# A change to a kernel

A Trainium2 kernel in raw Bass. Each change is traced through the code before it is run; then its result is given, and at the end why.

## The inputs

From the reference program:

~~~python
kernel_name = 'mk_gnn_preln_d4_gnn_r16_e433c6'
~~~

The reference program's inputs, by name, type and shape:

~~~text
x: float32 [6250, 32]
src: int32 [106250]
dst: int32 [106250]
edge_weight: float32 [106250]
L0_gnn_Wq: float32 [32, 32]
L0_gnn_Wk: float32 [32, 32]
L0_gnn_Wv: float32 [32, 32]
L0_gnn_Wo: float32 [32, 32]
L1_gnn_W1: float32 [32, 64]
L1_gnn_b1: float32 [64]
L1_gnn_g1w: float32 [64]
L1_gnn_g1b: float32 [64]
L1_gnn_g1a: float32 [64]
L1_gnn_W2: float32 [64, 64]
L1_gnn_b2: float32 [64]
L1_gnn_g2w: float32 [64]
L1_gnn_g2b: float32 [64]
L1_gnn_g2a: float32 [64]
L1_gnn_W3: float32 [64, 64]
L1_gnn_b3: float32 [64]
L1_gnn_g3w: float32 [64]
L1_gnn_g3b: float32 [64]
L1_gnn_g3a: float32 [64]
L1_gnn_W4: float32 [64, 64]
L1_gnn_b4: float32 [64]
L1_gnn_g4w: float32 [64]
L1_gnn_g4b: float32 [64]
L1_gnn_g4a: float32 [64]
L1_gnn_W5: float32 [64, 32]
L1_gnn_b5: float32 [32]
L1_gnn_g5w: float32 [32]
L1_gnn_g5b: float32 [32]
L1_gnn_g5a: float32 [32]
L2_gnn_W_fc: float32 [64, 32]
L2_gnn_W_attn: float32 [1, 128]
L2_gnn_W_encK: float32 [64, 64]
L2_gnn_b_encK: float32 [64]
L2_gnn_W_p1: float32 [64, 64]
L2_gnn_b_p1: float32 [64]
L2_gnn_W_p2: float32 [64, 64]
L2_gnn_b_p2: float32 [64]
L2_gnn_K_w0: float32 [64, 64]
L2_gnn_K_b0: float32 [64]
L2_gnn_K_w1: float32 [64, 64]
L2_gnn_K_b1: float32 [64]
L2_gnn_K_w2: float32 [64, 64]
L2_gnn_K_b2: float32 [64]
L2_gnn_U_w0: float32 [64, 64]
L2_gnn_U_b0: float32 [64]
L2_gnn_U_w1: float32 [64, 64]
L2_gnn_U_b1: float32 [64]
L2_gnn_U_w2: float32 [64, 64]
L2_gnn_U_b2: float32 [64]
L2_gnn_D: float32 [32, 32]
L3_gnn_W: float32 [64, 32]
L3_gnn_b: float32 [32]
~~~

## The kernel

This version passes the check below. Parts that the changes do not touch are left out, as marked.

~~~python
# ... lines 1 to 4 stand in the diff
ALU, ACT, AX = mybir.AluOpType, mybir.ActivationFunctionType, mybir.AxisListType
P = 128
N = 6250
NT = 50
NR = P * NT
NS = 49
ALIAS = NS * P
E = 106250
J = 832
EP = P * J
# ... lines 15 to 24 left out
HALF, QUARTER = NR // 2, NR // 4
# ... lines 26 to 44 left out
    at, out = 0, {}
    for k, (name, _, _, rows, cols) in enumerate(weight_plan()):
# ... lines 47 to 54 left out
    at, out = 0, {}
# ... lines 56 to 60 left out
def build(nc, x_in, src_in, dst_in, src_t_in, w_in, weights_in, vectors_in, out):
    ctx = ExitStack()
    with ctx:
# ... lines 64 to 69 left out
        S = Semaphores()
# ... lines 71 to 98 left out
        rden = sb("rden", [P, NT])
        a_src = sb("a_src", [P, NT])
        a_dst = sb("a_dst", [P, NT])
        shift_dst = sb("shift_dst", [P, NT])
# ... lines 103 to 106 left out
        joined = sb("joined", [P, P])
# ... lines 108 to 130 left out
        OD, OS = Order("d", 0), Order("s", 1)
        all_equal = sb("all_equal", [P, P])
        alias_i = sb("alias_i", [P, 1], I32)
        keys = dram("keys_d", (P, J))
# ... lines 135 to 144 left out
        def nodes(buf, f):
            return buf[:, 0:NT * f].rearrange("p (t f) -> p t f", f=f)
        def scalars(i):
            return small[:, i * NT:(i + 1) * NT]
        def over(col, f):
            return col.unsqueeze(2).broadcast_to([P, col.shape[1], f])
# ... lines 151 to 156 left out
        def turned(buf, f, at=0):
            return buf[:, at * CJ:(at + f) * CJ].rearrange("p (f j) -> p j f", f=f)
        def by_feature(buf, f, at=0):
# ... lines 160 to 164 left out
        def ready(dve, name):
            dve.drain()
            dve.sem_inc(S["made" if name in MADE else name], 1)
        def await_shown(engine, name):
            engine.wait_ge(S["shown"], SHOWN.index(name) + 1)
        def await_made(engine, name):
            engine.wait_ge(S["made"], MADE.index(name) + 1)
        R = {f: dram(f"runs{f}", (EP + 1 + P, f)) for f in (32, 41, 96)}
# ... lines 173 to 180 left out
        BEFORE = [t for t in range(NT) if t * 21 % NT < 21]
# ... lines 182 to 187 left out
        X = [region(4096 + b * 1024, 1024) for b in range(2)]
        XP = region(6144, 1024)
        M = region(7168, 1312)
        T = region(8480, 736)
# ... lines 192 to 214 left out
        part, part_i = region(30400, NT), region(30450, NT).bitcast(I32)
        SHIFT, CORNER = region(24000, P), region(24128, P)
        HOT_HALF = [region(0, HALF), region(32100, HALF)]
# ... lines 218 to 229 left out
        SEARCH = [region(at, J) for at in (32100, 32932, 33764, 34596, 25664, 26496)]
        SEARCHES = len(SEARCH)
# ... lines 232 to 252 left out
        OTHER = {"attend": [region(32100, HALF), region(37092, HALF)], "back": [region(16000, HALF), region(37092, HALF)]}
        NUM = {"attend": [region(40292, HALF)] * 2, "back": OTHER["back"]}
# ... lines 255 to 259 left out
        RING = [region(b * HALF, HALF) for b in range(3)] + [region(27250, HALF), region(40292, HALF)]
# ... lines 261 to 264 left out
        UNITS = {n: [region(at + b * QUARTER, QUARTER).bitcast(F16) for b in range(4)] for n, at in UNIT_AT.items()}
        HOT_PART = {"hsum": region(6400, HALF), "mean": region(14464, HALF)}
        PIECES = {"dh1": region(21248, 2400).bitcast(BF16).rearrange("p (t f) -> p t f", f=96)}
        for n, at in (("hsum", 16000), ("mean", 17664)):
# ... lines 269 to 283 left out
        WD = region(31744, P)
        UT = region(41188, 2048)
        UDR = [region(37092 + b * 1024, 1024) for b in range(2)]
# ... lines 287 to 292 stand in the diff
        DJ = J // 4
        DX = [region(at, DJ * 32) for at in (13312, 32100, 0, 6656)]
        DMASK = ps[:, 0:J]
# ... lines 296 to 299 left out
        EXPS = ps[:, 2304:2304 + HEADS * CJ]
        IOTA_S, COUNTING = ps[:, 2432:2560], ps[:, 2560:2560 + NT]
        IOTA = bank[7][:, 0:P]
# ... lines 303 to 309 stand in the diff
        TURN = {n: k for k, n in enumerate(PASSES)}
        FREE = {n: TURN[n] * (IT + 1) for n in TURN}
        SCANNED = {n: TURN[n] * (2 * IT + 1) for n in TURN}
        PREPARED = {n: TURN[n] * 2 * IT for n in TURN}
        LOADS = {"scores": 16, "umlp": 32, "dsum": 16}
        LOADED = {"scores": 0, "umlp": 16 * IT, "dsum": 48 * IT}
        CREDIT = 16
        STORED = {n: CREDIT + TURN[n] * 16 * IT for n in TURN}
# ... lines 318 to 323 left out
        ORDINAL = {n: k for k, (n, _, _) in enumerate(PRODUCTS)}
        DEPTH = {n: d for n, d, _ in PRODUCTS}
        WIDTH = {n: w for n, _, w in PRODUCTS}
# ... lines 327 to 330 left out
        for name, _, _ in PRODUCTS:
# ... lines 332 to 335 left out
        STEPS = [("W1", 8), ("nm2", PAIRED), ("nm3", PAIRED), ("nm4", PAIRED), ("nm5", PAIRED), ("x2", 4),
                 ("attend1", 4), ("attend0", 4),
                 ("K0", 8), ("K1", 8), ("K2", 8), ("KW", 7), ("H", 7), ("dK", 8), ("dK2", 8), ("dK1", 8), ("GK", 4),
                 ("dhf", 1), ("back0", 4), ("back1", 4), ("mean", 4)]
# ... lines 340 to 344 left out
        for layer in range(1, 6):
            TAKES[f"gcn{layer}"] = []
            for t in range(NS + 1):
                TAKES[f"gcn{layer}"].append((t % TILES, taken[t % TILES]))
                taken[t % TILES] += 1
        reads_of = lambda k: 2 if k % NT in BEFORE else 1
        BACK_READS = sum(reads_of(k) for k in range(2 * NT))
        PHASES = {"attend": (1, 0), "back": (0, 1)}
        HEIGHT = {"attend": NS, "back": NT}
        HALVES, halves = {}, [0] * 3
        for name, n in (("attend", 2 * NS), ("ahead", 2 * len(BEFORE))):
            HALVES[name] = []
            for k in range(n):
                HALVES[name].append((k % 3, halves[k % 3]))
# ... lines 359 to 366 stand in the diff
            todo = [(i, h, t, 1) for i, h in enumerate((1, 0)) for t in range(NS)]
            if name == "dh1":
                todo = [(q, q, t, 2) for q in range(4) for t in range(0, NT, 2)]
            for k, (i, which, t, n) in enumerate(todo):
                UNIT_TAKES[name].append((i, which, t, n, k % 4, units[k % 4]))
# ... lines 372 to 407 left out
        def product_dve(dve, name, take_out, cols_out):
            k, per = FIRST[name], P // DEPTH[name]
            for i, (g, n) in enumerate(batches(name)):
                dve.wait_ge(S["product"], k + i + 1)
                got = psO[(k + i) % 2][:, 0:n * per * cols_out].rearrange("p (t f) -> p t f", f=cols_out)
                end = min((g + n) * per, NT)
                take_out(slice(g * per, end), got[:, 0:end - g * per, :]).then_inc(S["product_taken"], 1)
        def plain(dst):
            return lambda t, got: nc.vector.tensor_copy(dst[:, t, :], got)
        def fetch(pool, dst, table, index):
            return pool.indirect_dma_start(dst, None, table, bass.IndirectOffsetOnAxis(ap=index, axis=0))
        def put(pool, table, index, source):
            return pool.indirect_dma_start(table, bass.IndirectOffsetOnAxis(ap=index, axis=0), source, None)
        def joins_dve(dve, o, first, last, bank_of):
# ... lines 422 to 426 left out
            dve.tensor_scalar(joined[:], ident[:], last, None, ALU.mult).then_inc(S["order_diag"], 1)
# ... lines 428 to 438 left out
        def joins_pe(pe, o, bank_of):
            pe.wait_ge(S["order_diag"], o.n + 1)
            pe.matmul(bank_of[:, 0:P], ones[:], joined[:], start=True, stop=True).then_inc(S["order_last_row"], 1)
        def runs_dve(dve, o):
            dve.tensor_tensor(o.count[:], o.upto[:], o.before[:], ALU.subtract).then_inc(S["order_upto"], 1)
# ... lines 444 to 455 left out
            dve.tensor_scalar(o.end[:], a, float(ZERO_ROW), None, ALU.add)
            dve.tensor_tensor(o.start[:], b, spares, ALU.add).then_inc(S["order_built"], 1)
            dve.drain()
        def join_rows_dve(dve, o):
# ... lines 460 to 463 left out
            dve.tensor_scalar(o.ends[:, 5:6], o.ends[:, 6:7], -1.0, spare, ALU.add, ALU.subtract)
# ... lines 465 to 467 left out
            dve.tensor_scalar(o.join[:], o.ends[:, 5:6], spare, None, ALU.add).then_inc(S["order_joined"], 1)
            dve.drain()
        def parts_dve(dve, o, key):
# ... lines 471 to 479 left out
            dve.tensor_copy(part_i[:], part[:]).then_inc(S["order_part"], 1)
        def parts_pe(pe):
            await_made(pe, "parts_compared")
            for t in range(NT):
                last = pe.matmul(bank[5][:, t:t + 1], PART_LE[:, t * P:(t + 1) * P], ones_bf[:, 0:1], start=True, stop=True,
                                 skip_group_check=True)
# ... lines 486 to 492 stand in the diff
            dve.scalar_tensor_tensor(o.upto[:], part[:], float(J), o.upto[:], ALU.mult, ALU.add)
            dve.tensor_scalar(SHIFT, digits[:], -1.0, part_id[:], ALU.add, ALU.is_equal)
# ... lines 495 to 506 left out
        def search_pool(pool, o):
            pool.wait_ge(S["order_keys"], 16)
            pool.wait_ge(S["order_part"], 1)
# ... lines 510 to 516 stand in the diff
        def keys_sp(sp, o):
            await_made(sp, "order_key")
            sp.dma_start(keys, key).then_inc(S["order_keys"], 16)
            sp.wait_ge(S["order_keys"], 16)
            sp.dma_start(o.ends[1:P, 0:1], keys[0:P - 1, J - 1:J], allow_slow_non_contiguous=True).then_inc(S["ends_read"], 16)
            sp.dma_start(o.ends[0:P - 1, 1:2], keys[1:P, 0:1], allow_slow_non_contiguous=True).then_inc(S["ends_read"], 16)
            sp.dma_start(o.ends[0:P - 1, 2:3], keys[1:P, J - 1:J], allow_slow_non_contiguous=True).then_inc(S["ends_read"], 16)
# ... lines 524 to 536 left out
        def finish_act(act, name, it, b, f, table, scanned, to):
            act.wait_ge(S["scanned"], it * 2 + (SCANNED[name] + b + 2))
            act.copy(rows(to, f), turned(scanned, f))
            act.drain()
            act.dma_start(chunk(table, it, b), rows(to, f)).then_inc(S[f"stored{b}"], 16)
        def scan(dve, mask, buf, f, kept, at=0, to=None, wide=32, goes_on=None):
            to = buf if to is None else to
# ... lines 544 to 546 left out
            for a in range(0, f, wide):
                n = min(f - a, wide)
                piece = slice((at + a) * CJ, (at + a + n) * CJ)
                dve.tensor_tensor_scan(to[:, piece], mask[:, 0:n * CJ], buf[:, piece], 0.0, ALU.mult, ALU.add)
            dve.drain()
            return dve.tensor_copy(kept[:, at:at + f], by_feature(to, f, at)[:, :, CJ - 1])
# ... lines 553 to 563 left out
        def carried_dve(dve, name):
            for b in range(2):
                dve.wait_ge(S[f"stored{b}"], STORED[name] + 16 * IT)
            dve.sem_inc(S["carried"], 1)
        def ends_dve(dve, name, f, crossing):
            n = TURN[name]
            dve.wait_ge(S["crossed"], n + 1)
            dve.wait_ge(S["join_read"], 16 * (n + 1))
# ... lines 572 to 577 stand in the diff
            pe.wait_ge(S["carried"], TURN[name] + 1)
            pe.matmul(crossing[:, 0:f], o.equal[:], carry[:, 0:f], start=True, stop=True).then_inc(S["crossed"], 1)
        def ends_pool(pool, name, o, f, to):
            n = TURN[name]
            pool.wait_ge(S["carried"], n + 1)
            pool.wait_ge(S["order_joined"], o.n + 1)
            fetch(pool, joined[:, 0:f], R[f], o.join[:]).then_inc(S["join_read"], 16)
            pool.wait_ge(S["join"], n + 1)
            put(pool, R[f], o.join[:], joined[:, 0:f]).then_inc(S["joined"], 16)
            pool.wait_ge(S["joined"], 16 * (n + 1))
            for t in range(NT):
                fetch(pool, to[:, t * f:(t + 1) * f], R[f], o.end[:, t:t + 1]).then_inc(S["ends"], 16)
        def tiles_sp(sp, name):
            for t, (b, n) in enumerate(TAKES[name]):
# ... lines 592 to 600 left out
        def paired_pe(pe, layer, f, i):
            name, to = f"nm{layer}", paired_bank(layer)
            pe.wait_ge(S["fm_taken"], STEP[name] + i)
            for r in range(4 * i, min(4 * i + 4, PAIRS)):
                last = pe.matmul(to[:, r % 4 * 2 * f:r % 4 * 2 * f + 2 * f], FM[:, r * P:(r + 1) * P], BLOCK[layer],
                                 start=True, stop=True, skip_group_check=True)
            last.then_inc(S["fm_made"], 1)
        def paired_dve(dve, layer, f):
            own = OWN[:, 0:NT * f].rearrange("p (h t f) -> p t h f", h=2, f=f)
            scale = dis[:].rearrange("p (h t) -> p t h", h=2)
            for i in range(PAIRED):
                n = min(4, PAIRS - 4 * i)
                at = slice(4 * i, 4 * i + n)
                got = paired_bank(layer)[:, 0:n * 2 * f].rearrange("p (t h f) -> p t h f", h=2, f=f)
                dve.wait_ge(S["fm_made"], STEP[f"nm{layer}"] + i + 1)
                dve.tensor_tensor(own[:, at], got, scale[:, at].unsqueeze(3).broadcast_to([P, n, 2, f]), ALU.mult).then_inc(S["fm_taken"], 1)
# ... lines 617 to 694 left out
        def to_nodes_pe(pe, name, source, rows_in, f, weight, banks, more=()):
# ... lines 696 to 716 left out
            for t in range(NT):
                to = banks[t // per][:, t % per * f:(t % per + 1) * f]
# ... lines 719 to 731 left out
        def gradient_pe(pe):
            for t in range(NT):
                to = bank[4 + t // 16][:, t % 16 * 32:t % 16 * 32 + 32]
# ... lines 735 to 788 left out
        def quarters_pe(pe):
            for i, q, t0, n, b, at in UNIT_TAKES["dh1"]:
                if t0 == 0:
                    await_made(pe, "gk_split")
# ... lines 793 to 795 left out
                for t in range(t0, t0 + n):
                    if t == NS:
                        await_made(pe, "gk_whole")
# ... lines 799 to 833 left out
        def await_units(engine, name, i):
            _, _, _, _, b, at = [take for take in UNIT_TAKES[name] if take[0] == i][-1]
# ... lines 836 to 891 left out
        def pieces(name, phases):
            back = name == "back"
            n = 0
            for j, phase in enumerate(PHASES[name]):
                for t in range(HEIGHT[name]):
                    if back and t in BEFORE:
                        continue
                    for h in range(2):
                        if phase in phases:
                            yield (4 * NS + 8 * len(BEFORE) if back else 0) + n, (4 * NS if back else 0) + n, n % 4, j * HEIGHT[name] + t, phase, t, h
                        n += 1
        MADE_BY_PHASE = 2 * (NT - len(BEFORE))
        def read_of(name, k):
            return HALVES[name][k] if name == "attend" else RING_TAKES[sum(reads_of(i) for i in range(k))]
# ... lines 906 to 913 left out
        def weigh_act(act, name, own):
            turn = {"attend": 1, "back": 3}[name]
            seen = set()
            expo, tanh = EXPO[name], TANH[name]
            for k, used, b, _, phase, t, h in pieces(name, (0, 1)):
# ... lines 919 to 925 left out
                act.activation(tanh[b], piece_of(OTHER[name][phase], h), ACT.Tanh, bias=own[:, t:t + 1])
                act.drain()
                last = act.activation(expo[b], tanh[b], ACT.Exp, scale=0.5, bias=half[:])
# ... lines 929 to 937 stand in the diff
                dve.wait_ge(S["weights_made"], k + 1)
                last = dve.tensor_tensor(expo[b], expo[b], piece_of(counts_of(name, p), h), ALU.mult)
                if h == 1:
                    last.then_inc(gone_of(name, p), 1)
                if squared_late(k):
                    dve.tensor_tensor(tanh[b], tanh[b], tanh[b], ALU.mult)
                dve.drain()
                dve.scalar_tensor_tensor(tanh[b], tanh[b], -1.0, expo[b], ALU.add, ALU.mult).then_inc(S["weighed"], 1)
        def sum_piece(pe, own, t, h, weights, done):
            for c in range(4):
                for kind, moving in enumerate(weights):
                    last = pe.matmul(bank[4 * h + c][64 * kind:64 * kind + 33, 0:400], own[:, t, :], moving[:, 400 * c:400 * c + 400],
                                     start=t == 0, stop=done, skip_group_check=True)
            return last
        def weigh_pe(pe, name, own, phase):
# ... lines 953 to 958 stand in the diff
                    if (t, h) in made:
                        k, b = made[t, h]
                        pe.wait_ge(S["weighed"], k + 1)
                        sum_piece(pe, own, t, h, (EXPO[name][b], TANH[name][b]), t == height - 1).then_inc(S["weights_used"], 1)
                    else:
                        p, n = RING_TAKES[sum(reads_of(i) for i in range(j * NT + t)) + h]
# ... lines 965 to 981 left out
        def ahead_act(act):
            act.wait_ge(S["crossed"], TURN["umlp"] + 1)
            base = 4 * NS
            todo = list(ahead())
            def tanh_act(i):
                _, j, phase, t, h = todo[i]
# ... lines 988 to 1017 left out
        def ahead_sp(sp):
            base = 4 * NS
            todo = list(ahead())
            def load(j):
                _, _, phase, t, _ = todo[2 * j]
# ... lines 1023 to 1040 left out
        def numerators_in(dve, name, phase):
            for k in range(4):
                n = min(7, NT // 2 - 7 * k)
                got = bank[k][:, 0:n * 66].rearrange("p (t a f) -> p a t f", a=2, f=33)
# ... lines 1045 to 1055 left out
        def back_sp(sp, reads):
            read = [(k, h) for k in range(2 * NT) for h in range(reads_of(k))]
            for i in reads:
                k, h = read[i]
                phase, t = k // NT, k % NT
                p, n = RING_TAKES[i]
                sp.wait_ge(gone(p), n)
                if t in BEFORE:
                    piece = 2 * (phase * len(BEFORE) + BEFORE.index(t)) + h
                    source = WEIGHED[piece * P:(piece + 1) * P, :]
                else:
                    source = TURNED[t * P:(t + 1) * P, phase * HALF:(phase + 1) * HALF]
                to = RING[p] if t in BEFORE else RING[p][:, 0:QUARTER].bitcast(F16)
                sp.dma_start(to, source, max_dma_last_dim=6400).then_inc(came(p), 16)
# ... lines 1070 to 1099 left out
        def edges_sp(sp):
            sp.wait_ge(S["sorted"], 16 * J)
# ... lines 1102 to 1125 left out
        def count_dve(dve, it, b):
            for u in range(8):
# ... lines 1128 to 1133 left out
                dve.tensor_tensor(hi.rearrange("p (c q) -> p c q", q=NT + 1)[:, :, 0:NT],
                                  IOTA_S[:, 0:NT].unsqueeze(1).broadcast_to([P, GROUP, NT]),
                                  over(hi_q[:, at], NT), ALU.is_equal).then_inc(S["count_hot"], 1)
# ... lines 1137 to 1175 left out
        def rank_dve(dve):
            with dve.Fori(0, IT) as it:
                for k in range(16):
# ... lines 1179 to 1186 left out
                    dve.tensor_tensor(hi.rearrange("p (c q) -> p c q", q=NT + 1)[:, :, 0:NT],
                                      IOTA[:, 0:NT].unsqueeze(1).broadcast_to([P, GROUP, NT]),
                                      over(hi_q[:, at], NT), ALU.is_equal).then_inc(S["rank_hot"], 1)
# ... lines 1190 to 1199 left out
        def rank_pe(pe):
# ... lines 1201 to 1221 left out
            with pe.Fori(0, IT) as it:
                for k in range(16):
# ... lines 1224 to 1232 left out
                    for i in range(GROUP):
                        to = bank[5 + k % 2][:, i * (NT + 1):(i + 1) * (NT + 1)]
# ... lines 1235 to 1245 left out
        def sort_pool(pool):
            for c in range(J):
                if c == ALIAS_AT:
                    pool.wait_ge(S["rows_kept"], 16 * 4)
                    fetch(pool, a_dst[:, NS:NT], ROW["a_dst"], alias_i[:]).then_inc(S["alias_whole"], 16)
                if c % GROUP == 0:
                    pool.wait_ge(S["places_made"], c // GROUP + 3)
                put(pool, SORTED, pos_q[:, GROUP + c:GROUP + c + 1], SDE[:, 3 * c:3 * c + 3]).then_inc(S["sorted"], 16)
# ... lines 1254 to 1267 left out
        def merge_dve(dve, p, k):
            n = -(-J // (2 * p)) * 2 * p
            (ka, kb), (wa, wb) = sides(LK, p, k, n), sides(LW, p, k, n)
            _, b, g, _ = ka.shape
# ... lines 1272 to 1348 left out
        def hot_dve(dve):
            target = norm_cols[:, 18:19]
            for t in range(NT):
                to = HOT_HALF[t * P // HALF][:, t * P % HALF:t * P % HALF + P]
# ... lines 1353 to 1406 left out
        HK = HEADS * (DH + 1)
        LEFT, SUM_W41 = slice(HEADS, HEADS + HK), slice(HEADS + HK, HEADS + HK + 1)
        GCN = {1: 32, 2: 64, 3: 64, 4: 64, 5: 32}
        def scores_ends_dve(dve):
# ... lines 1411 to 1419 left out
            dve.sem_inc(S["carried"], 1)
# ... lines 1421 to 1425 left out
            dve.wait_ge(S["join_read"], 16)
# ... lines 1427 to 1444 left out
            dve.sem_inc(S["join"], 1)
        def scores_ends_pe(pe):
            pe.wait_ge(S["carried"], 1)
            pe.matmul(psB[0][:, 0:HEADS * P], ones[:], T[:, 0:HEADS * P], start=True, stop=True).then_inc(S["shown"], 1)
            await_made(pe, "carry_scaled")
            pe.matmul(bank[3][:, 0:41], OD.equal[:], carry[:, 0:41], start=True, stop=True).then_inc(S["crossed"], 1)
        block = ctx.enter_context(nc.Block())
        @block.vector
        def _(dve):
# ... lines 1454 to 1554 left out
            for it in range(IT):
                for b in range(2):
# ... lines 1557 to 1559 left out
                    carried = T[:, 4 * W4:4 * W4 + HK]
# ... lines 1561 to 1619 left out
            await_ends(dve, "scores")
# ... lines 1621 to 1681 left out
            for made, t, got in node_banks("x2", 32, bank):
                dve.wait_ge(S["fm_made"], made)
                dve.tensor_tensor(x[:, t, :], x[:, t, :], got, ALU.add).then_inc(S["fm_taken"], 1)
# ... lines 1685 to 1705 left out
            hx, qn = nodes(HX, 32), QN.rearrange("p (t f) -> p t f", f=33)
            for phase in PHASES["attend"]:
                weigh_dve(dve, "attend", phase)
                if phase == 1:
                    alias_dve(dve, "attend")
                    dve.wait_ge(S["sorted"], 16 * J)
                numerators_dve(dve, "attend", phase)
                for t, got, shares in numerators_in(dve, "attend", phase):
# ... lines 1714 to 1718 left out
                    dve.tensor_copy(qn[:, t, :], shares).then_inc(S["fm_taken"], 1)
# ... lines 1720 to 1742 left out
            for made, t, got in node_banks("KW", 64, bank):
                dve.wait_ge(S["fm_made"], made)
                dve.tensor_copy(both[:, t, 0:64], got).then_inc(S["fm_taken"], 1)
# ... lines 1746 to 1807 left out
            for k in range(2 * IT):
# ... lines 1809 to 1813 left out
                for u in range(UG):
# ... lines 1815 to 1822 left out
                    got = GIVEN.rearrange("p (j f) -> p j f", f=64)
                    dve.tensor_copy(turned(UM[b], 32, 64)[:, t, :], got[:, :, 0:32])
                    dve.tensor_copy(rows(UDR[b], 32)[:, t, :], got[:, :, 32:64]).then_inc(S["d_made"], 1)
# ... lines 1826 to 1842 left out
            await_ends(dve, "umlp")
            ready(dve, "hd_made")
            for k in range(7):
                dve.wait_ge(S["fm_made"], STEP["H"] + k + 1)
                to, got = by_feature_of(HFM, k, 7)
                dve.tensor_copy(to, got).then_inc(S["fm_taken"], 1)
# ... lines 1849 to 1863 left out
            for k in range(8):
                at = slice(400 * k, 400 * k + 400)
# ... lines 1866 to 1868 left out
            dve.tensor_copy(nodes(D_SRC, 32), nodes(HD, FS)[:, :, 64:FS])
            for made, t, got in node_banks("GK", 32, bank):
                dve.wait_ge(S["fm_made"], made)
                dve.tensor_copy(nodes(GK, 32)[:, t, :], got).then_inc(S["fm_taken"], 1)
            ready(dve, "gk_made")
            split_dve(dve, nodes(GK, 32), slice(0, NS))
            ready(dve, "gk_split")
            dve.wait_ge(S["alias_whole"], 32)
            split_dve(dve, nodes(GK, 32), slice(NS, NT))
            ready(dve, "gk_whole")
            for q in range(4):
                quarter_dve(dve, q)
            ready(dve, "dh_made")
            dve.sem_inc(S["scanned"], 1)
            dve.wait_ge(S["prepared"], PREPARED["dsum"] + 1)
            for c in range(4):
                dve.wait_ge(S[f"loaded{c % 2}"], LOADED["dsum"] + LOADS["dsum"] * (c // 2 + 1))
# ... lines 1886 to 1892 left out
                    dve.drain()
                dve.sem_inc(S["scanned"], 1)
            for b in range(2):
# ... lines 1896 to 1930 stand in the diff
                    dve.tensor_copy(gn[:, t, :], shares).then_inc(S["fm_taken"], 1)
            dve.drain()
            x1, tmp, tmp2, y = X1S.rearrange("p (t f) -> p t f", f=33), nodes(region(0, 1600), 32), nodes(region(1600, 1600), 32), region(3200, 1664)
            yy, yd, t2 = nodes(y, 32), nodes(region(4864, 1600), 32), nodes(region(6464, 1600), 32)
            shift_src = scalars(3)
            dve.tensor_tensor(tmp, gn[:, :, 0:32], x1[:, :, 0:32], ALU.mult)
            dve.drain()
            dve.tensor_reduce(shift_src, tmp, AX.X, ALU.add)
            dve.drain()
            dve.tensor_tensor(shift_src, shift_src, gn[:, :, 32], ALU.subtract)
            dve.drain()
            dve.tensor_scalar(shift_src, shift_src, -0.25, None, ALU.mult)
            dve.tensor_scalar(shift_dst[:], shift_dst[:], -0.25, None, ALU.mult)
            dve.drain()
            dve.tensor_tensor(tmp, over(shift_src, 32), FC_S.unsqueeze(1).broadcast_to([P, NT, 32]), ALU.mult)
            dve.tensor_tensor(tmp2, over(shift_dst[:], 32), FC_D.unsqueeze(1).broadcast_to([P, NT, 32]), ALU.mult)
            dve.drain()
            dve.tensor_tensor(tmp, tmp, tmp2, ALU.add)
            dve.drain()
            dve.tensor_tensor(yy, tmp, yn[:, :, 0:32], ALU.add)
# ... lines 1951 to 1954 left out
            dve.tensor_tensor(t2[:, :, 0:16], yy[:, :, 16:32], yd[:, :, 0:16], ALU.subtract)
            dve.scalar_tensor_tensor(t2[:, :, 16:32], yy[:, :, 0:16], -1.0, yd[:, :, 16:32], ALU.mult, ALU.subtract)
            dve.drain()
            x = nodes(XRES, 32)
            dve.tensor_tensor(x, x, t2, ALU.add)
            dve.drain()
            h = nodes(HX, 32)
            norm_relu(dve, 9, h, x, tmp)
# ... lines 1963 to 1976 left out
            for made, t, got in node_banks("mean", 32, bank):
                dve.wait_ge(S["fm_made"], made)
                dve.tensor_tensor(cat[:, t, 32:64], got, over(scalars(4)[:, t], 32), ALU.mult).then_inc(S["fm_taken"], 1)
# ... lines 1980 to 1988 left out
        def _(act):
# ... lines 1990 to 2068 left out
            def sums_act(k):
# ... lines 2070 to 2074 left out
                act.dma_start(by_edge(R[FS])[:, step(k), :], rows(UOUT, FS)).then_inc(S[f"stored{b}"], 16)
# ... lines 2076 to 2104 left out
            act.wait_ge(S["scanned"], SCANNED["dsum"] + 1)
            act.copy(DMASK, OD.same[:]).then_inc(S["prepared"], 1)
# ... lines 2107 to 2110 left out
            act.wait_ge(S["fm_made"], STEP["dhf"] + 1)
            for c in range(4):
                act.wait_ge(S["scanned"], SCANNED["dsum"] + c + 2)
                act.dma_start(by_edge(R[32])[:, quarter(c), :], rows(DX[c], 32, DJ)).then_inc(S[f"stored{c % 2}"], 16)
                if c + 2 < 4:
                    rows_act(c + 2)
            for b in range(2):
                act.wait_ge(S[f"stored{b}"], STORED["dsum"] + 16 * 2)
# ... lines 2119 to 2123 left out
        def _(pe):
# ... lines 2125 to 2179 left out
            pe.matmul(bank[7][:, 0:P], ones[:], joined[:], start=True, stop=True, skip_group_check=True).then_inc(S["shown"], 1)
# ... lines 2181 to 2187 left out
            def hsum_waits(i):
                if i == 0:
                    await_made(pe, "hx_split")
                if i == 1:
                    await_made(pe, "a_made")
# ... lines 2193 to 2270 left out
            await_made(pe, "hd_made")
            to_features_pe(pe, "H", nodes(HD, FS)[:, :, 0:64], 7)
            layer_pe(pe, "dK", lambda c: w_of("U2_T", c, 64, 64), 64, HFM)
            layer_pe(pe, "dK2", lambda c: w_of("K2", c, 64, 64), 64, HFM, after="dK")
            layer_pe(pe, "dK1", lambda c: w_of("K1", c, 64, 64), 64, HFM, after="dK2")
            to_nodes_pe(pe, "GK", HFM, 64, 32, lambda c: WG[64 * c:64 * c + 64, :], bank)
            quarters_pe(pe)
# ... lines 2278 to 2284 stand in the diff
                numerators_pe(pe, "back", phase)
            product_pe(pe, "D_T", weights[:, WAT["D_T"][0]:WAT["D_T"][0] + P], region(3200, 1664))
            halves_pe(pe, "mean", lambda i: await_made(pe, "h3_split"))
# ... lines 2288 to 2291 left out
        def _(pool):
# ... lines 2293 to 2301 left out
            search_pool(pool, OD)
# ... lines 2303 to 2305 left out
            for t in range(NT):
                put(pool, XQ, OD.start[:, t:t + 1], Q[:, t * 32:(t + 1) * 32]).then_inc(S["spread"], 16)
            pool.wait_ge(S["tables_kept"], 16 * 2)
            fetch(pool, spread_carry[:, 0:32], TB["q"], OD.first[:]).then_inc(S["first_read"], 16)
            join_end_pool(pool, OD)
            with pool.Fori(0, IT) as it:
                for b in range(2):
                    pool.wait_ge(S[f"fed{b}"], it * 16 + 16)
                    pool.sem_inc(S["paced"], 1)
                    for j in range(CJ):
                        fetch(pool, G[b][:, j * 64:(j + 1) * 64], TB["kv"], idx[b][:, j:j + 1]).then_inc(S[f"rows{b}"], 16)
            await_made(pool, "w_cells_made")
            pool.wait_ge(S["zeroed"], 16 * (NS + 1))
            for c in range(J):
                if c == ENDS_AT:
                    ends_pool(pool, "scores", OD, 41, ENDS41)
                put(pool, CELLS["w"], cell_w[:, c:c + 1], val_w[:, c:c + 1]).then_inc(S["cells_w"], 16)
            pool.wait_ge(S["zeroed"], 16 * (NS + 1 + NT))
            for c in range(J):
                put(pool, CELLS["c"], cell_w[:, c:c + 1], val_c[:, c:c + 1]).then_inc(S["cells_c"], 16)
# ... lines 2326 to 2332 left out
            for c in range(52):
                if c == XK_AT:
                    pool.wait_ge(S["order_built"], 2)
                    await_made(pool, "ka_made")
                    pool.wait_ge(S["filled"], 16 * (FILLS + 52))
                    for t in range(NT):
                        put(pool, XK, OS.start[:, t:t + 1], KA[:, t * P:(t + 1) * P]).then_inc(S["spread"], 16)
                    pool.wait_ge(S["tables_kept"], 16 * 4)
                    fetch(pool, spread_carry[:, 0:P], TB["ka"], OS.first[:]).then_inc(S["first_read"], 16)
# ... lines 2342 to 2344 left out
                for j in range(16):
                    fetch(pool, GS[c % STAGES][:, j * 64:(j + 1) * 64], TB["a2"],
# ... lines 2347 to 2359 left out
            for k in range(2 * IT):
                pool.wait_ge(S[f"to_give{k % STAGES}"], 16 * (k // STAGES + 1))
                for j in range(CJ):
                    if j == 8 and k + 2 < 2 * IT:
                        load(k + 2)
                    put(pool, XD, at_d[:, CJ * k + j:CJ * k + j + 1],
                        GS[k % STAGES][:, j * 32:(j + 1) * 32]).then_inc(S[f"given{k % STAGES}"], 16)
                    if 2 * k + j // 16 == HD_AT and j % 16 == 15:
                        ends_pool(pool, "umlp", OS, FS, HD)
# ... lines 2369 to 2375 stand in the diff
        @block.sync
        def _(sp):
            flat = lambda t: t.rearrange("p j -> (p j)")
            nat = lambda t: flat(t).rearrange("(i c q) -> c i q", i=13, q=P)
            as_chunks = lambda buf, a: buf[a].rearrange("c (i q) -> c i q", q=P)
            lower, upper = slice(0, 64), slice(64, P)
            sp.dma_start(DST_I, dst_in).then_inc(S["dst_read"], 16)
            sp.dma_start(nodes(XRES, 32), by_node(x_in)).then_inc(S["weights"], 16)
# ... lines 2384 to 2389 left out
            keys_sp(sp, OD)
# ... lines 2391 to 2395 left out
            for f in R:
                sp.dma_start(R[f][EP:EP + P, :], ZERO[:, 0:f]).then_inc(S["filled"], 16)
                sp.dma_start(R[f][EP + P:EP + P + 1, :], ZERO[0:1, 0:f]).then_inc(S["filled"], 16)
# ... lines 2399 to 2401 left out
            for name, source, f in (("kv", KV, 64), ("q", Q, 32)):
                sp.dma_start(by_node(TB[name]), nodes(source, f)).then_inc(S["tables_kept"], 16)
            upto_sp(sp, OD)
            sp.dma_start(row_of("count_d"), OD.count[:], allow_slow_non_contiguous=True).then_inc(S["rows_kept"], 16)
# ... lines 2406 to 2418 left out
            for step in range(2 * IT):
# ... lines 2420 to 2423 left out
                sp.dma_start(rows(X[b], 32), by_edge(XQ)[:, at, :]).then_inc(S[f"loaded{b}"], 16)
# ... lines 2425 to 2435 left out
            def broadcast(to, name, groups, done):
                width, size = NR // groups, P // groups
                for g in range(groups):
                    sp.dma_start(to[g * size:(g + 1) * size, :], ROW[name][g * width:(g + 1) * width, :].rearrange("n o -> o n").broadcast_to([size, width])).then_inc(S[done], 16)
# ... lines 2440 to 2462 left out
            def others(row, to, phases=(0, 1)):
                for phase in phases:
                    sp.dma_start(to[phase], ROW[row][phase * HALF:(phase + 1) * HALF, :].rearrange("n o -> o n").broadcast_to([P, HALF])).then_inc(S[f"other{phase}"], 16)
# ... lines 2466 to 2470 left out
            await_made(sp, "a_made")
            sp.dma_start(by_node(TB["a2"]), nodes(A2N, 64)).then_inc(S["tables_kept"], 16)
# ... lines 2473 to 2479 left out
            await_made(sp, "ka_made")
            sp.dma_start(by_node(TB["ka"]), nodes(KA, P)).then_inc(S["tables_kept"], 16)
# ... lines 2482 to 2484 left out
            for step in range(2 * IT):
                it, b = step // 2, step % 2
                sp.wait_ge(S["prepared"], PREPARED["umlp"] + step)
                at = slice(step * CJ, step * CJ + CJ)
# ... lines 2489 to 2493 left out
            sp.wait_ge(S["carried"], TURN["umlp"] + 1)
# ... lines 2495 to 2500 left out
            for name, to in (("k0", K0), ("k1", K1)):
                sp.dma_start(to, KEEP[name]).then_inc(S["rows_read"], 16)
            await_made(sp, "hd_made")
            sp.dma_start(SPILLED, SPILL).then_inc(S["spilled"], 16)
            sp.wait_ge(S["fm_taken"], STEP["dK"])
            await_made(sp, "gk_made")
            sp.dma_start(by_node(TB["gk"]), nodes(GK, 32)).then_inc(S["tables_kept"], 16)
# ... lines 2508 to 2510 left out
            sp.wait_ge(S["stored0"], STORED["dsum"] + 16)
            others("a_src", OTHER["back"], (0,))
# ... lines 2513 to 2524 stand in the diff
            whole = (NS - 1) * P
            result = nodes(region(0, 1600), 32)
# ... lines 2527 to 2529 left out
def kernel(**inputs):
    import numpy as np
    import concourse.bacc as bacc
    from concourse.bass_utils import run_bass_kernel_spmd as run
# ... lines 2534 to 2552 left out
        at, size = places[name]
# ... lines 2554 to 2563 left out
~~~

## The check

Each version is built for the chip and then run in the instruction-level simulator with its race detector on. The run must end, and the outputs must be finite and agree with the reference within bounds. A version can fail by a data race, a semaphore race, a deadlock, NaN or inf, wrong values, a read of memory that it has not written, or a refusal by the build. The simulator fills memory that was never written with NaN and refuses most reads of bytes that still belong to an earlier tile.

## Change 1, to the kernel above

~~~diff
--- before.py
+++ after.py
@@ -1,4 +1,5 @@
 from contextlib import ExitStack
+import functools
 import concourse.bass as bass
 from concourse import mybir
 F32, I32, BF16, F16 = mybir.dt.float32, mybir.dt.int32, mybir.dt.bfloat16, mybir.dt.float16
@@ -287,6 +288,9 @@
         MASKS = [bank[4 + b][:, 0:16 * CJ] for b in range(2)]
         DOWN, GIVEN = bank[6], bank[7]
         HD = region(0, NT * FS)
+        GROUPS_D = [slice(0, 8), slice(8, 16), slice(16, 32), slice(32, 48), slice(48, NT)]
+        GROUP_AT = {2: 1, 6: 2, 10: 3, 11: 4}
+        SHIFT_AT, FOUR_SLOTS = 12, 20
         HFM, COUNT64S = region(19200, HALF), region(22400, HALF)
         D_SRC, D_DST = region(39140, QUARTER), region(37092, QUARTER)
         GK = region(24000, QUARTER)
@@ -303,7 +307,7 @@
         MADE = ["zeros", "order_key", "kvq_in", "parts_compared", "kvq_made", "upto_made", "digits_made", "chain_made", "folds_made", "iota_kept",
                 "w_cells_made", "join_shifts", "carry_scaled", "hot_made", "degree", "Wo_in", "dis_made", "own_made",
                 "count_made", "starts_made", "blocks_made", "x1_made", "a_dst_row", "alias_diag", "alias_spread", "edges_made", "A_in", "hx_made",
-                "hx_split", "a_made", "ka_made", "hd_made", "gk_made", "gk_split", "gk_whole", "dh_made", "b_made",
+                "hx_split", "a_made", "ka_made", "hd_made", "gk_made", "gk_split", "gk_whole", "dh_made", "b0_made", "b1_made", "b2_made", "b3_made", "b4_made",
                 "shift_made", "D_T_in", "h3_made", "h3_split", "mean_taken", "L3_in", "result"]
         SHOWN = ["parts_counted", "before_turned", "cols_turned", "folded", "maxima_crossed", "count_summed", "a_dst_turned", "alias_row"]
         PASSES = ["scores", "umlp", "dsum"]
@@ -359,8 +363,9 @@
                 halves[k % 3] += 1
         RING_TAKES, ring_taken = [], halves + taken[0:2]
         for k in range(BACK_READS):
-            RING_TAKES.append((k % 5, ring_taken[k % 5]))
-            ring_taken[k % 5] += 1
+            p = (0, 1, 2, 4)[k % 4] if k < FOUR_SLOTS else k % 5
+            RING_TAKES.append((p, ring_taken[p]))
+            ring_taken[p] += 1
         UNIT_TAKES, units = {}, [0] * 4
         for name in ("hsum", "dh1", "mean"):
             UNIT_TAKES[name] = []
@@ -486,7 +491,7 @@
             last.then_inc(S["shown"], 1)
         def search_dve(dve, o):
             for t in range(NT):
-                dve.wait_ge(S[f"search{t % SEARCHES}"], 16 * (t // SEARCHES + 1))
+                dve.wait_ge(S[f"fetched{t % SEARCHES}"], 16 * (t // SEARCHES + 1))
                 dve.tensor_scalar(SEARCHED, SEARCH[t % SEARCHES], node_id[:, t:t + 1], 0.0,
                                   ALU.is_le, ALU.add, accum_out=o.upto[:, t:t + 1]).then_inc(S["searched"], 1)
                 dve.drain()
@@ -510,7 +515,7 @@
             for t in range(NT):
                 if t >= SEARCHES:
                     pool.wait_ge(S["searched"], t - SEARCHES + 1)
-                fetch(pool, SEARCH[t % SEARCHES], keys, part_i[:, t:t + 1]).then_inc(S[f"search{t % SEARCHES}"], 16)
+                fetch(pool, SEARCH[t % SEARCHES], keys, part_i[:, t:t + 1]).then_inc(S[f"fetched{t % SEARCHES}"], 16)
         def join_end_pool(pool, o):
             pool.wait_ge(S["order_upto_rows"], 16 * (o.n + 1))
             fetch(pool, o.ends[:, 6:7], o.upto_rows, o.last[:]).then_inc(S["order_join_end"], 16)
@@ -572,6 +577,20 @@
             dve.tensor_tensor(joined[:, 0:f], joined[:, 0:f], crossing[:, 0:f], ALU.add)
             dve.drain()
             dve.sem_inc(S["join"], 1)
+        def ends_in_groups_pool(pool, o, f, to):
+            n = TURN["dsum"]
+            pool.wait_ge(S["carried"], n + 1)
+            pool.wait_ge(S["order_joined"], o.n + 1)
+            fetch(pool, joined[:, 0:f], R[f], o.join[:]).then_inc(S["join_read"], 16)
+            pool.wait_ge(S["join"], n + 1)
+            put(pool, R[f], o.join[:], joined[:, 0:f]).then_inc(S["joined"], 16)
+            pool.wait_ge(S["joined"], 16 * (n + 1))
+            for g, tiles in enumerate(GROUPS_D):
+                for t in range(tiles.start, tiles.stop):
+                    fetch(pool, to[:, t * f:(t + 1) * f], R[f], o.end[:, t:t + 1]).then_inc(S[f"fetched{g}"], 16)
+        def await_group(dve, g):
+            searched = len(range(g, NT, SEARCHES))
+            dve.wait_ge(S[f"fetched{g}"], 16 * (searched + GROUPS_D[g].stop - GROUPS_D[g].start))
         def await_ends(dve, name):
             dve.wait_ge(S["ends"], 16 * NT * (TURN[name] + 1))
         def ends_pe(pe, name, o, f, crossing):
@@ -929,9 +948,12 @@
                 if not squared_late(k):
                     last = act.activation(tanh[b], tanh[b], ACT.Square)
                 last.then_inc(S["weights_made"], 1)
-        def weigh_dve(dve, name, phase):
+        def weigh_dve(dve, name, phase, between=()):
             expo, tanh = EXPO[name], TANH[name]
-            for k, _, b, i, _, _, h in pieces(name, (phase,)):
+            between = dict(between)
+            for k, _, b, i, _, t, h in pieces(name, (phase,)):
+                for at in [at for at in sorted(between) if at <= t]:
+                    between.pop(at)()
                 p, n = read_of(name, i)
                 if h == 0:
                     dve.wait_ge(came_of(name, p), 16 * (n + 1))
@@ -953,6 +975,10 @@
             made = {(t, h): (k, b) for k, _, b, _, _, t, h in pieces(name, (phase,))}
             j, height = PHASES[name].index(phase), HEIGHT[name]
             for t in range(height):
+                if name == "back" and phase == 0:
+                    for g, tiles in enumerate(GROUPS_D):
+                        if t == tiles.start:
+                            await_made(pe, f"b{g}_made")
                 if t == NS and phase == 0:
                     pe.wait_ge(S["alias_whole"], 48)
                 for h in range(2):
@@ -1896,35 +1922,46 @@
                 dve.wait_ge(S[f"stored{b}"], STORED["dsum"] + 16 * 2)
             dve.sem_inc(S["carried"], 1)
             ends_dve(dve, "dsum", 32, bank[3])
-            await_ends(dve, "dsum")
             dhf = nodes(DHF, 32)
             dve.wait_ge(S["fm_made"], STEP["dhf"] + 1)
             for k in range(4):
                 t = slice(16 * k, min(16 * k + 16, NT))
                 got = bank[4 + k][:, 0:(t.stop - t.start) * 32].rearrange("p (t f) -> p t f", f=32)
-                last = dve.tensor_tensor(dhf[:, t, :], nodes(D_DST, 32)[:, t, :], got, ALU.add)
+                last = dve.tensor_copy(dhf[:, t, :], got)
             last.then_inc(S["fm_taken"], 1)
             dve.drain()
             c, tmp = scalars(0), nodes(GN, 32)
             dve.wait_ge(S["spilled"], 32)
             b33 = B33.rearrange("p (t f) -> p t f", f=33)
-            dve.tensor_tensor(tmp, hx, dhf, ALU.mult)
-            dve.drain()
-            dve.tensor_reduce(c, tmp, AX.X, ALU.add)
-            dve.tensor_tensor(b33[:, :, 0:32], dhf, over(rden[:], 32), ALU.mult)
-            dve.drain()
-            dve.tensor_tensor(b33[:, :, 32], c, rden[:], ALU.mult)
-            ready(dve, "b_made")
-            dve.tensor_tensor(tmp, b33[:, :, 0:32], qn[:, :, 0:32], ALU.mult)
-            dve.tensor_tensor(scalars(1), b33[:, :, 32], qn[:, :, 32], ALU.mult)
-            dve.drain()
-            dve.tensor_reduce(scalars(2), tmp, AX.X, ALU.add)
-            dve.drain()
-            dve.tensor_tensor(shift_dst[:], scalars(2), scalars(1), ALU.subtract)
-            ready(dve, "shift_made")
+            def group_dve(g):
+                t = GROUPS_D[g]
+                await_group(dve, g)
+                dve.tensor_tensor(dhf[:, t, :], dhf[:, t, :], nodes(D_DST, 32)[:, t, :], ALU.add)
+                dve.drain()
+                dve.tensor_tensor(tmp[:, t, :], hx[:, t, :], dhf[:, t, :], ALU.mult)
+                dve.tensor_tensor(b33[:, t, 0:32], dhf[:, t, :], over(rden[:, t], 32), ALU.mult)
+                dve.drain()
+                dve.tensor_reduce(c[:, t], tmp[:, t, :], AX.X, ALU.add)
+                dve.drain()
+                dve.tensor_tensor(b33[:, t, 32], c[:, t], rden[:, t], ALU.mult)
+                ready(dve, f"b{g}_made")
+            def shift_dve():
+                dve.tensor_tensor(tmp, b33[:, :, 0:32], qn[:, :, 0:32], ALU.mult)
+                dve.tensor_tensor(scalars(1), b33[:, :, 32], qn[:, :, 32], ALU.mult)
+                dve.drain()
+                dve.tensor_reduce(scalars(2), tmp, AX.X, ALU.add)
+                dve.drain()
+                dve.tensor_tensor(shift_dst[:], scalars(2), scalars(1), ALU.subtract)
+                ready(dve, "shift_made")
+            group_dve(0)
             yn, gn = YN.rearrange("p (t f) -> p t f", f=33), GN.rearrange("p (t f) -> p t f", f=33)
             for phase in PHASES["back"]:
-                weigh_dve(dve, "back", phase)
+                if phase == 0:
+                    steps = {at: functools.partial(group_dve, g) for at, g in GROUP_AT.items()}
+                    steps[SHIFT_AT] = shift_dve
+                    weigh_dve(dve, "back", phase, steps)
+                else:
+                    weigh_dve(dve, "back", phase)
                 numerators_dve(dve, "back", phase)
                 for t, got, shares in numerators_in(dve, "back", phase):
                     dve.tensor_copy(yn[:, t, :], got)
@@ -2278,7 +2315,6 @@
             await_made(pe, "dh_made")
             gradient_pe(pe)
             ends_pe(pe, "dsum", OD, 32, bank[3])
-            await_made(pe, "b_made")
             for phase in PHASES["back"]:
                 pe.wait_ge(S["fm_taken"], STEP[f"back{phase}"])
                 weigh_pe(pe, "back", B33.rearrange("p (t f) -> p t f", f=33), phase)
@@ -2369,7 +2405,7 @@
                     if 2 * k + j // 16 == GK_AT and j % 16 == 15:
                         pool.wait_ge(S["tables_kept"], 16 * 5)
                         fetch(pool, GK[:, NS * 32:NT * 32], TB["gk"], alias_i[:]).then_inc(S["alias_whole"], 16)
-            ends_pool(pool, "dsum", OD, 32, D_DST)
+            ends_in_groups_pool(pool, OD, 32, D_DST)
             pool.wait_ge(S["tables_kept"], 16 * 6)
             await_made(pool, "shift_made")
             fetch(pool, B33[:, NS * 33:NT * 33], TB["b33"], alias_i[:]).then_inc(S["alias_whole"], 16)
@@ -2513,12 +2549,13 @@
             sp.wait_ge(S["stored0"], STORED["dsum"] + 32)
             back_sp(sp, range(2))
             sp.wait_ge(S["stored1"], STORED["dsum"] + 32)
-            back_sp(sp, range(2, 3))
-            await_made(sp, "b_made")
+            back_sp(sp, range(2, 12))
+            await_made(sp, "b4_made")
             sp.dma_start(by_node(TB["b33"]), nodes(B33, 33)).then_inc(S["tables_kept"], 16)
             others("a_src", OTHER["back"], (1,))
+            back_sp(sp, range(12, FOUR_SLOTS))
             await_made(sp, "shift_made")
-            back_sp(sp, range(3, BACK_READS))
+            back_sp(sp, range(FOUR_SLOTS, BACK_READS))
             sp.wait_ge(S["fm_taken"], STEP["mean"])
             units_sp(sp, "mean")
             await_made(sp, "result")
~~~

### Trace

1. The hunks, in order.
 - `import functools`.
 - New constants: `GROUPS_D` (five tile ranges), `GROUP_AT` {2:1, 6:2, 10:3, 11:4}, `SHIFT_AT` 12, `FOUR_SLOTS` 20.
 - `MADE`: `b_made` becomes `b0_made` to `b4_made`.
 - `RING_TAKES`: the first 20 reads use slots 0, 1, 2, 4.
 - `search_dve` and `search_pool`: semaphores `search*` become `fetched*`.
 - New `ends_in_groups_pool` and `await_group` on `fetched0` to `fetched4`.
 - `weigh_dve` gains `between` callbacks keyed by tile.
 - `weigh_pe` waits per group in phase 0 of back.
 - The dsum tail of the vector block is split into `group_dve` and `shift_dve`.
 - PE drops its `b_made` wait, Pool calls the grouped ends.
 - SP issues reads 2..11, waits `b4_made`, stores b33, loads `OTHER` 1, issues 12..19, waits `shift_made`, then issues the rest.

2. Fetch semaphores. The search gives residues 0 and 1 of 50 tiles nine fetches each, and residues 2 to 5 eight each. `len(range(g, NT, SEARCHES))` gives 9, 9, 8, 8, 8 for g 0..4, since `SEARCHES` is 6. Group 0 therefore waits for 16*(9+8) = 272, and group 4 for 16*(8+2) = 160. `search_dve` waits with no pass offset and the printed caller is `search_pool(pool, OD)`, so one search is counted. All search increments were awaited through `searched` before the later fetches. Each group needs its full total, so a partial DMA count cannot satisfy it. Closed.

3. Group arithmetic. Does the split use anything early? `dhf` is first a `tensor_copy` of the PSUM result, drained; then each group adds `D_DST` for its own tiles after `await_group`. `tmp` and `b33[..., 0:32]` follow a drain, the reduce follows a drain, and column 32 follows another. `ready` drains before it increments. For 8 tiles the shapes are [P, 8, 32], with `over(rden[:, t], 32)` the same. The groups cover 0..50 without gap. Order within the vector queue holds.

4. Memory of the earlier reads. `HALF` is 3200, so slot 4 is 40292..43492 and overlaps `D_SRC` (39140..40740). Read 3 goes there now before `b4_made`. SP has first waited `stored1` for `STORED["dsum"] + 32`, and ACT issues those stores after `act.wait_ge(S["fm_made"], STEP["dhf"] + 1)`, which follows the gradient matmuls. Slots 0, 1 and 2 overlap `DX[2]` (0..6656) and `DX[3]` (6656..13312), whose stores are awaited. `D_DST` is 37092..38692, outside all four slots, and its overwrite by `OTHER["back"][1]` stands behind `b4_made`. The suspicion closes.

5. Read numbers by tile. `BEFORE = [t for t in range(NT) if t * 21 % NT < 21]` gives for t = 0..12 the residues 0, 21, 42, 13, 34, 5, 26, 47, 18, 39, 10, 31, 2. So tiles 0, 3, 5, 8, 10, 12 are in `BEFORE` and take two reads each; the others take one. The reads are: t0 = 0,1; t1 = 2; t2 = 3; t3 = 4,5; t4 = 6; t5 = 7,8; t6 = 9; t7 = 10; t8 = 11,12; t9 = 13; t10 = 14,15; t11 = 16; t12 = 17,18; t13 = 19.

6. SP's first trips. Reads 0..3 go to slots 0, 1, 2, 4. Read 4 reuses slot 0 after PE has used read 0, which needs `b0_made`, made before `weigh_dve`. Read 6 reuses slot 2 after DVE has consumed t1. Read 7 reuses slot 4 after DVE has consumed t2, and group 1, which runs first, needs only Pool's fetches. Read 9 follows PE's use of read 5 (t3), and read 11 follows PE's use of read 7 (t5). PE passes tiles 0..7 under `b0_made`. All reads to 11 can be issued. SP then stands at `await_made(sp, "b4_made")`.

7. Who meets `b4_made`? `await_made` waits for the count `MADE.index(name) + 1`. The entries after `b4_made` start with `shift_made`, which comes from the same DVE stream and later, so only `group_dve(4)` brings the count there. `weigh_dve` runs it when a piece has t >= 11: `for at in [at for at in sorted(between) if at <= t]: between.pop(at)()`.

8. DVE's trips in phase 0 of back. `pieces` skips tiles in `BEFORE` (`if back and t in BEFORE: continue`), so the tiles are 1, 2, 4, 6, 7, 9, 11, and so on. At t = 2 it pops group 1, and at t = 6 group 2. At t = 7 nothing. At t = 9 the keys left are 10, 11 and 12, none <= 9, so nothing is popped. Does t = 9 get its data? `read_of` takes `RING_TAKES[sum(reads_of(i) for i in range(9))]`. That sum is 2+1+1+2+1+2+1+1+2 = 13, so it is read 13.

9. Slot and count for read 13. The slot is (0,1,2,4)[13 % 4] = 1. The reads on slot 1 are 1, 5, 9, 13, so n is the starting count plus 3. DVE executes `dve.wait_ge(came_of(name, p), 16 * (n + 1))`, which needs 16*(start+4). SP has issued only 1, 5 and 9 on that slot, leaving it at 16*(start+3). Could another line issue read 13? In SP's printed sequence it lies only in `back_sp(sp, range(12, FOUR_SLOTS))`, behind `b4_made`.

10. The cycle. DVE waits at t = 9 for read 13. SP waits for `b4_made` before read 13. `b4_made` comes from DVE at t = 11, after t = 9 in program order. Vector is one in-order stream and SP's program is sequential, so timing cannot break this. PE also stops: tile 8 is the start of group 1, whose `b1_made` has come, but its second half is read 12, likewise unissued. Group 3 at key 10 fares no better, since it too is popped at t = 11.

11. The other placement. `SHIFT_AT` 12 is popped at t = 13, before read 19 is waited for. The preceding piece t = 11 needs read 16, inside 12..19. That wait would be satisfiable, in contrast to the one in step 10, but it is never reached.

12. Weighing. The slot overlaps, semaphore totals and group arithmetic hold in the printed lines. The circular wait between DVE at tile 9 and SP at `b4_made` follows from fixed counts on every schedule, and no data fault comes before it. The forecast is that the run stops in a deadlock early in phase 0 of back.

Verdict before the run: it deadlocks (chance of passing: 4 in 100).

### Result

The version deadlocked.

~~~text
DeadlockException: Deadlock detected!
simulate(): machine quiescent with 41 timeline(s) still parked — deadlock:
  core 0 I-12646: parked on SemWait { wait: SyncWait { sync_type: semaphore, id: 177, ant_name: Some("weights_used"), wait_mode: sem_ge_imm, wait_value: Some(207), wait_reg: None }, receive_overhead_ns: 8 }
  core 0 I-25515: parked on SemWait { wait: SyncWait { sync_type: semaphore, id: 169, ant_name: Some("part0"), wait_mode: sem_ge_imm, wait_value: Some(816), wait_reg: None }, receive_overhead_ns: 29 }
  core 0 I-42513: parked on SemWait { wait: SyncWait { sync_type: semaphore, id: 215, ant_name: Some("tables_kept"), wait_mode: sem_ge_imm, wait_value: Some(96), wait_reg: None }, receive_overhead_ns: 8 }
[cut]
~~~

## Trying a fix

Step 10 found it. `part0` at 816 = 16*(47+3+1) is PE waiting for read 12, `tables_kept` at 96 is Pool waiting for the b33 store, and `weights_used` at 207 is likely ACT. SP must issue reads 12 and 13 before `b4_made`. The message is cut.

~~~diff
--- before.py
+++ after.py
@@ -2550,9 +2550,9 @@
             back_sp(sp, range(2))
             sp.wait_ge(S["stored1"], STORED["dsum"] + 32)
-            back_sp(sp, range(2, 12))
+            back_sp(sp, range(2, 14))
             await_made(sp, "b4_made")
             sp.dma_start(by_node(TB["b33"]), nodes(B33, 33)).then_inc(S["tables_kept"], 16)
             others("a_src", OTHER["back"], (1,))
-            back_sp(sp, range(12, FOUR_SLOTS))
+            back_sp(sp, range(14, FOUR_SLOTS))
             await_made(sp, "shift_made")
             back_sp(sp, range(FOUR_SLOTS, BACK_READS))
~~~

Read 12 needs only PE's use of read 8 at tile 5, under `b0_made`; read 13 needs DVE's use of read 9 at tile 6. DVE then passes tile 9 and makes groups 3 and 4 at tile 11 before waiting for read 16. Shift runs at tile 13 before read 19 is awaited. Slots 0 and 1 are already in use, so no new memory is touched. A later fault hidden by the deadlock, in left-out regions, is the main risk. Chance of passing: 82 in 100.

The patched version passed the check.

The run confirms that the cycle is gone, with values within bounds; the patched version was not run on a chip. The patch cures the fault and gives up no part of the change: groups 3 and 4 still run at tile 11. That the `weights_used` wait is ACT's is a guess at left-out lines. The literals 14, 20 and `GROUP_AT` still have to be kept in step by hand.

## Why change 1 failed

The rule comes from the code: SP and Vector each run their program in order, so every read that Vector needs before it makes `b4_made` must be issued before SP waits for it. The kernel before the change was safe because `b_made` and `shift_made` both came before `weigh_dve` began. A chip would hang too (not run): the Trainium skill's page on hangs names unsatisfiable semaphore waits as a cause.

The trace in hindsight. The forecast was right, by the real cause. Steps 5 and 7 to 10 decided it: the read table of step 5, and slot 1 and its count in step 9, recompute correctly.

Step 2 is false in "All search increments were awaited through `searched` before the later fetches": in `search_pool` the last wait is 49 - 6 + 1 = 44 of 50. The last six rest on Pool's waits for `carried` and `order_joined`, which Vector raises in its own order after its search waits; the lines that place the search are partly left out. The totals 272 and 160 stand.

Step 4's closure of slot 4 over `D_SRC` rests on gradient lines partly left out. The patched version keeps those four slots, so the simulator found no fault there.

To carry over. When a producer's work is moved into callbacks keyed by tile inside a consuming loop, and a loader waits for the last callback, find the tile where that callback really runs (skipped tiles delay it) and count the loads that the producer needs to reach it, directly or through an engine that it waits for. Check that the loader issues them all before its wait. Here tile 10's reads 14 and 15, which PE alone takes, may come after it.
